# A change to a kernel

A Trainium2 kernel in raw Bass. Each change is traced through the code before it is run; then its result is given, and at the end why.

## The inputs

From the reference program:

~~~python
kernel_name = 'mk_xattn_seq_d4_seqx_r4_9c9aa0'
~~~

The reference program's inputs, by name, type and shape:

~~~text
x: float32 [8, 100, 512]
ctx_2048: float32 [8, 361, 512]
mask_BxS2_ik0: int32 [8, 361]
mask_Bx1xSxS2_ff0: float32 [8, 1, 100, 361]
L0_xattn_q_w: float32 [512, 512]
L0_xattn_q_b: float32 [512]
L0_xattn_kv_w: float32 [512, 1024]
L0_xattn_kv_b: float32 [1024]
L0_xattn_out_w: float32 [512, 512]
L0_xattn_out_b: float32 [512]
L0_xattn_postnorm_w: float32 [512]
L0_xattn_mlp_w1: float32 [512, 2048]
L0_xattn_mlp_b1: float32 [2048]
L0_xattn_mlp_w2: float32 [2048, 512]
L0_xattn_mlp_b2: float32 [512]
L1_xattn_ln1_w: float32 [512]
L1_xattn_ln1_b: float32 [512]
L1_xattn_ln2_w: float32 [512]
L1_xattn_ln2_b: float32 [512]
L1_xattn_maa_x: float32 [512]
L1_xattn_maa_w: float32 [512]
L1_xattn_maa_k: float32 [512]
L1_xattn_maa_v: float32 [512]
L1_xattn_maa_r: float32 [512]
L1_xattn_maa_g: float32 [512]
L1_xattn_maa_w1: float32 [512, 160]
L1_xattn_maa_w2: float32 [5, 32, 512]
L1_xattn_time_decay: float32 [512]
L1_xattn_decay_w1: float32 [512, 64]
L1_xattn_decay_w2: float32 [64, 512]
L1_xattn_faaaa: float32 [32, 16, 1]
L1_xattn_Wr: float32 [512, 512]
L1_xattn_Wk: float32 [512, 512]
L1_xattn_Wv: float32 [512, 512]
L1_xattn_Wg: float32 [512, 512]
L1_xattn_Wo: float32 [512, 512]
L1_xattn_gn_w: float32 [512]
L1_xattn_gn_b: float32 [512]
L1_xattn_fmaa_k: float32 [512]
L1_xattn_fmaa_r: float32 [512]
L1_xattn_fWk: float32 [512, 512]
L1_xattn_fWr: float32 [512, 512]
L1_xattn_fWv: float32 [512, 512]
L2_xattn_ln1_scale: float32 [512]
L2_xattn_ln1_offset: float32 [512]
L2_xattn_wq1: float32 [512, 2048]
L2_xattn_bq1: float32 [2048]
L2_xattn_wk1: float32 [512, 2048]
L2_xattn_bk1: float32 [2048]
L2_xattn_wv1: float32 [512, 2048]
L2_xattn_bv1: float32 [2048]
L2_xattn_wo1: float32 [2048, 512]
L2_xattn_bo1: float32 [512]
L2_xattn_bias_k1: float32 [1, 1, 16, 128]
L2_xattn_bias_v1: float32 [1, 1, 16, 128]
L2_xattn_ln2_scale: float32 [512]
L2_xattn_ln2_offset: float32 [512]
L2_xattn_wq2: float32 [512, 2048]
L2_xattn_bq2: float32 [2048]
L2_xattn_wk2: float32 [512, 2048]
L2_xattn_bk2: float32 [2048]
L2_xattn_wv2: float32 [512, 2048]
L2_xattn_bv2: float32 [2048]
L2_xattn_wo2: float32 [2048, 512]
L2_xattn_bo2: float32 [512]
L2_xattn_bias_k2: float32 [1, 1, 16, 128]
L2_xattn_bias_v2: float32 [1, 1, 16, 128]
L2_xattn_ln_mlp_scale: float32 [512]
L2_xattn_ln_mlp_offset: float32 [512]
L2_xattn_w_fc1: float32 [512, 2048]
L2_xattn_b_fc1: float32 [2048]
L2_xattn_w_fc2: float32 [2048, 512]
L2_xattn_b_fc2: float32 [512]
L3_xattn_Wq: float32 [512, 512]
L3_xattn_bq: float32 [512]
L3_xattn_Wk: float32 [512, 128]
L3_xattn_bk: float32 [128]
L3_xattn_Wv: float32 [512, 128]
L3_xattn_bv: float32 [128]
L3_xattn_Wo: float32 [512, 512]
L3_xattn_bo: float32 [512]
L3_xattn_gamma: float32 [512]
L3_xattn_beta: float32 [512]
~~~

## The kernel

This version passes the check below. Parts that the changes do not touch are left out, as marked.

~~~python
from contextlib import ExitStack
import concourse.bass as bass
from concourse import mybir
F32 = mybir.dt.float32
F32R = mybir.dt.float32r
I32 = mybir.dt.int32
ALU = mybir.AluOpType
ACT = mybir.ActivationFunctionType
AX = mybir.AxisListType
P = 128
B, L, D = 8, 100, 512
S = 361
KT = D // P
HALF = 4 * L
HALVES = B * L // HALF
MASKED = -1e30
# ... lines 17 to 22 left out
class Split:
    def __init__(self, ctx, nc, name, shape, side="left"):
        self.hi = ctx.enter_context(nc.sbuf_tensor(f"{name}_hi", shape, F32R, side=side))
        self.lo = ctx.enter_context(nc.sbuf_tensor(f"{name}_lo", shape, F32R, side=side))
    def round(self, act, cut, value):
        return act.activation(cut(self.hi), value, ACT.Copy)
    def rest(self, dve, cut, value):
        return dve.tensor_tensor(cut(self.lo), value, cut(self.hi).bitcast(F32), ALU.subtract)
# ... lines 31 to 33 left out
        self.hi, self.lo = parts.hi, parts.lo
def product(pe, out, a, b, cut_a, cut_b, start, stop):
    pe.matmul(out, cut_a(a.hi), cut_b(b.hi), start=start, stop=False)
    pe.matmul(out, cut_a(a.hi), cut_b(b.lo), start=False, stop=False)
    return pe.matmul(out, cut_a(a.lo), cut_b(b.hi), start=False, stop=stop)
def at(batch, events, event, back=0):
    return events * (batch + 2 - back) + event + 1
# ... lines 41 to 77 left out
def setup(nc, k, ins, ctx, pre):
    k.ident = ctx.enter_context(nc.sbuf_tensor("ident", [P, P], F32))
# ... lines 80 to 83 left out
    k.X = ctx.enter_context(nc.sbuf_tensor("X", [L, B, D], F32))
# ... lines 85 to 96 left out
    with ExitStack() as own:
# ... lines 98 to 100 left out
        ps_kv = own.enter_context(nc.psum_tensor("ps_kv_b", [P, KT], F32))
        ps = own.enter_context(nc.psum_tensor("ps_setup", [P, len(PARAM_TILES), P], F32))
# ... lines 103 to 114 left out
        def _(dve):
# ... lines 116 to 120 left out
            dve.tensor_copy(k.params[:, tile, first:first + n], ps_kv[:]).then_inc(copied, 1)
# ... lines 122 to 169 left out
        def _(pe):
# ... lines 171 to 175 left out
            for t in range(len(PARAM_TILES)):
                last = pe.transpose(ps[:, t, :], rows[:, t, :], k.ident[:])
            last.then_inc(turned, 1)
def load_tokens_of(sp, k, ins, b):
    whole = 3 * T0
    rest = S - whole
# ... lines 182 to 184 left out
    sp.dma_start(hcat[0:rest, 3, :], context[b, whole:S, :]).then_inc(k.tokens_loaded[b % 2], 16)
    sp.dma_start(hcat[rest:rest + L, 3, :], ins["x"][b]).then_inc(k.tokens_loaded[b % 2], 16)
def layer0_attention(nc, k, ins, ctx, attT):
# ... lines 188 to 216 left out
    BANKS = 2
    number = {tile: n for n, tile in enumerate(started)}
    def sem(name):
        return k.sems.take(name)
    with ExitStack() as own:
# ... lines 222 to 294 left out
        def _(sp):
# ... lines 296 to 298 left out
            def load_mask(b):
                if b:
                    sp.wait_ge(masked, b)
                sp.dma_start(mask_i[:], mask[b:b + 1, :].squeeze(0).partition_broadcast(L)).then_inc(mask_loaded, 16)
# ... lines 303 to 308 left out
            for b in range(B):
# ... lines 310 to 312 left out
                for part, src in (("hi", hT[b % 2].hi), ("lo", hT[b % 2].lo)):
                    sp.dma_start(k.ctxT[part][b].bitcast(F32), src[:, :, 0:S + 1].bitcast(F32)).then_inc(ctxT_stored[b % 2], 16)
# ... lines 315 to 330 left out
        def _(pool):
            k.sems.clear_ended(pool)
            for h in range(HEADS):
# ... lines 334 to 342 left out
                if 0 <= b < B:
                    pool.tensor_tensor(k.Y[:, b, :], k.X[:, b, :], k.out_rows["out_b"][:], ALU.add).then_inc(residual, 1)
# ... lines 345 to 437 left out
        def _(act):
            def evacuate(kind, b, j):
                s, src = b % 2, bank(kind, b, j)
                if kind == "t":
# ... lines 442 to 446 left out
                    hT[s].round(act, lambda y: y[:, j, :], src[:, 0:N0]).then_inc(rounded, 1)
# ... lines 448 to 465 left out
            for t in range(KT):
                act.wait_ge(kv_loaded[t], 16)
                for n, w in enumerate((keys_w, values_w)):
                    w.round(act, lambda y: y[:, t, :], kv_w[t % 2][:, n:2 * D:2]).then_inc(w_rounded, 1)
# ... lines 470 to 474 left out
            for g in range(HEADS + ATTEND):
# ... lines 476 to 488 left out
                if h >= 0 and h % H0 == H0 - 1:
                    b = h // H0
                    act.wait_ge(attended, QUADS * (b + 1))
                    act.activation(attT[:, :, b * L:(b + 1) * L], ps_att[:, 0:QUADS * L].rearrange("p (m l) -> p m l", l=L),
                                   ACT.Copy).then_inc(att_copied, 1)
        @block.vector
        def _(dve):
            def evacuate(kind, b, j):
                s, src = b % 2, bank(kind, b, j)
                if kind == "t":
                    dve.wait_ge(rounded, KT * b + j + 1)
                    hT[s].rest(dve, lambda y: y[:, j, :], src[:, 0:N0]).then_inc(rest_done, 1)
# ... lines 501 to 513 left out
                elif kind == "o":
                    dve.wait_ge(out_done, b + 1)
                    dve.wait_ge(residual, b + 1)
                    dve.tensor_tensor(k.Y[:, b, :], k.Y[:, b, :], src[0:L, :], ALU.add).then_inc(out_added, 1)
# ... lines 518 to 536 left out
            for s in range(2):
                dve.memset(mask_add[s][:, S:S + L], 0.0)
                last = dve.memset(mask_add[s][:, S + L:N0], MASKED)
            last.then_inc(prepared, 1)
            for t in range(KT):
                for n, w in enumerate((keys_w, values_w)):
                    dve.wait_ge(w_rounded, 2 * t + n + 1)
                    w.rest(dve, lambda y: y[:, t, :], kv_w[t % 2][:, n:2 * D:2]).then_inc(w_split, 1)
# ... lines 545 to 572 left out
class Tiles:
# ... lines 574 to 589 left out
        before = self.first[stage] + j - len(self.banks)
# ... lines 591 to 595 left out
    def wait_out(self, eng, stage, tiles=None):
        last = {}
# ... lines 598 to 609 left out
    for half in range(halves):
# ... lines 611 to 629 left out
def round_tiles(act, tiles, stage, split, whole, rounded):
    for j in range(2 * KT):
        half, t = divmod(j, KT)
        tiles.wait_out(act, stage, [j])
        split.round(act, lambda x: half_tokens(x, t, half), half_tokens(whole, t, half)).then_inc(rounded, 1)
def split_tiles(dve, split, whole, rounded):
    for j in range(2 * KT):
        half, t = divmod(j, KT)
# ... lines 638 to 643 left out
def norm_half_dve(dve, k, src, dst, stats, eps, half, n):
    sem = k.stat_sem
    for c in range(4):
        b = 4 * half + c
        last = dve.bn_stats(stats.six[:, b, :], src[:, b, :])
    last.then_inc(sem["summed"], 1)
    dve.wait_ge(sem["summed"], n + 1)
    for c in range(4):
        b = 4 * half + c
        last = dve.bn_aggr(stats.mean_var[:, b, :], stats.six[:, b, :])
    last.then_inc(sem["aggregated"], 1)
    dve.wait_ge(sem["aggregated"], n + 1)
    r = slice(4 * half, 4 * half + 4)
    dve.tensor_scalar(stats.shifted[:, r], stats.mean_var[:, r, 1], eps, None, ALU.add).then_inc(sem["shifted"], 1)
    dve.wait_ge(sem["inverted"], n + 1)
    for c in range(4):
        b = 4 * half + c
        dve.tensor_scalar(dst[:, b, :], src[:, b, :], stats.mean_var[:, b, 0:1], stats.inverse[:, b:b + 1],
                          ALU.subtract, ALU.mult).then_inc(sem["normed"], 1)
# ... lines 663 to 676 left out
def norm_features(nc, k, ctx, name, dst, scale, offset, eps, split=None, state=None, add_row=None, halves=HALVES,
# ... lines 678 to 682 left out
    with ExitStack() as own:
# ... lines 684 to 686 left out
        tiles = Tiles(k, name, psum_banks(nc, own, f"{name}_ps", 8), [("T", halves * KT, "ad")])
# ... lines 688 to 712 left out
        def _(pe):
            turn_tokens(pe, k, tiles, "T", N, lambda b: pe.wait_ge(k.stat_sem["normed"], 4 * n0 + b + 1), halves)
        @block.scalar
        def _(act):
            for j in tiles.mine("a", "T"):
                half, t = divmod(j, KT)
                tiles.wait_filled(act, "T", j)
                act.activation(tile_of(t, half), by_batch(tiles.bank("T", j)[:, 0:HALF]), ACT.Identity,
                               bias=column(k, offset, t), scale=column(k, scale, t)).then_inc(tiles.emptied["a"], 1)
            if split is not None:
                round_tiles(act, tiles, "T", split, dst, rounded)
        @block.vector
        def _(dve):
            for half in range(halves):
                norm_half_dve(dve, k, k.X, N, stats, eps, half, n0 + half)
            for j in tiles.mine("d", "T"):
                half, t = divmod(j, KT)
                tiles.wait_filled(dve, "T", j)
                dve.tensor_scalar(tile_of(t, half), by_batch(tiles.bank("T", j)[:, 0:HALF]), column(k, scale, t),
                                  column(k, offset, t), ALU.mult, ALU.add).then_inc(tiles.emptied["d"], 1)
# ... lines 733 to 760 left out
def mlp(nc, k, ctx, name, hT, w1, w2, bias1, func, first):
# ... lines 762 to 768 left out
    with ExitStack() as own:
        own.callback(k.sems.end_phase)
        up_w = Split(own, nc, f"{name}_up", [P, KT, F_MLP])
        down_w = Split(own, nc, f"{name}_down", [P, FT, D])
        staged = first.staged
        g = [own.enter_context(nc.sbuf_tensor(f"{name}_g{i}", [P, HALF], F32)) for i in range(2)]
        gT = [Split(own, nc, f"{name}_gT{i}", [P, CHUNK, HALF]) for i in range(2)]
# ... lines 776 to 793 left out
        def piece_of(kind, c):
            if kind == "up":
                cols = slice(c * CHUNK * P, (c + 1) * CHUNK * P)
# ... lines 797 to 863 left out
        def _(act):
            def round_piece(kind, c):
# ... lines 866 to 868 left out
                weight.round(act, cut, view(staged[n % STAGES])).then_inc(w_rounded, 1)
            def copy_sums(act, steps):
# ... lines 871 to 873 left out
                for m in range(0, KT, 2):
                    act.activation(staged[m][:, 0:HALF], sums[m][:, 0:HALF], ACT.Copy).then_inc(copied_act, 1)
            round_piece("up", 0)
            for step in range(STEPS):
# ... lines 878 to 882 left out
                for f in range(CHUNK):
# ... lines 884 to 892 left out
                    gT[step % 2].round(act, lambda x: x[:, f, :], g[n % 2][:]).then_inc(g_rounded, 1)
# ... lines 894 to 897 left out
        def _(dve):
            def split_piece(kind, c):
# ... lines 900 to 902 left out
                weight.rest(dve, cut, view(staged[n % STAGES])).then_inc(w_split, 1)
# ... lines 904 to 909 left out
            def add(b):
                dve.wait_ge(token_turned, b + 1)
                x = k.X[:, b, :]
                dve.tensor_tensor(x, x, token_bank(b)[0:L, :], ALU.add).then_inc(added, 1)
            split_piece("up", 0)
            for step in range(STEPS):
# ... lines 916 to 920 left out
                for f in range(CHUNK):
                    n = step * CHUNK + f
                    dve.wait_ge(g_rounded, n + 1)
                    gT[step % 2].rest(dve, lambda x: x[:, f, :], g[n % 2][:]).then_inc(g_split, 1)
                    if half > 0:
                        for b in ADD_AT.get((c, f), ()):
                            add(b)
# ... lines 928 to 930 left out
            for b in range(4, B):
                add(b)
def layer0_output(nc, k, ins, ctx, attT, split, prefetch):
    with ExitStack() as own:
# ... lines 935 to 938 left out
        last = B - 1
# ... lines 940 to 954 left out
        def _(pe):
            for t in range(KT):
                mm = pe.matmul(tiles.bank("out", 0)[0:L, :], attT[:, t, last * L:(last + 1) * L], out_w[:, t, :],
# ... lines 958 to 961 left out
        def _(pool):
            k.sems.clear_ended(pool)
            for half in range(HALVES):
                r = slice(4 * half, 4 * half + 4)
# ... lines 966 to 968 left out
            for b in range(B):
                pool.tensor_tensor(k.X[:, b, :], k.X[:, b, :], mlp_b2[:], ALU.add)
        @block.scalar
        def _(act):
            tiles.wait_out(act, "out")
            act.activation(square[:], Y[:, last, :], ACT.Square, accum_out=sum_squares[:, last:B]).then_inc(squared, 1)
            for j in tiles.mine("a", "hT"):
                tiles.wait_filled(act, "hT", j)
                act.activation(half_tokens(hT, j % KT, j // KT), tiles.bank("hT", j)[:, 0:HALF], ACT.Copy,
# ... lines 978 to 980 left out
        def _(dve):
            for half in range(HALVES):
                r = slice(4 * half, 4 * half + 4)
                if half:
                    tiles.wait_filled(dve, "out", 0)
                    dve.tensor_tensor(Y[:, last, :], Y[:, last, :], tiles.bank("out", 0)[0:L, :], ALU.add
                                      ).then_inc(tiles.emptied["d"], 1)
                    dve.wait_ge(squared, 1)
                dve.tensor_scalar(mean_square[:, r], sum_squares[:, r], 1.0 / D, 1e-6, ALU.mult, ALU.add
                                  ).then_inc(meaned, 1)
                dve.wait_ge(inverted, half + 1)
                for c in range(4):
                    b = 4 * half + c
                    dve.tensor_scalar(Y[:, b, :], Y[:, b, :], inverse[:, b:b + 1], None, ALU.mult
                                      ).then_inc(normed, 1)
            for j in tiles.mine("d", "hT"):
                tiles.wait_filled(dve, "hT", j)
                dve.tensor_scalar(half_tokens(hT, j % KT, j // KT), tiles.bank("hT", j)[:, 0:HALF],
                                  column(k, "L0_xattn_postnorm_w", j % KT), None, ALU.mult
                                  ).then_inc(tiles.emptied["d"], 1)
            split_tiles(dve, split, hT, rounded)
H1, N1 = 32, 16
# ... lines 1003 to 1005 left out
PREV = L + 1
def prev_tokens(t, tile, half, first):
    return t[:, tile, 4 * half:4 * half + 4, first:first + L]
def by_batch(ap):
    return ap.rearrange("p (b l) -> p b l", l=L)
# ... lines 1011 to 1018 left out
def copy_weight(tiles, engine, eng, stage, dst):
    for t in tiles.mine(engine, stage):
        tiles.wait_filled(eng, stage, t)
        if engine == "a":
            eng.activation(dst[:, t, :], tiles.bank(stage, t)[:], ACT.Copy).then_inc(tiles.emptied["a"], 1)
# ... lines 1024 to 1027 left out
        for half in range(HALVES):
# ... lines 1029 to 1036 left out
def layer1_mixing(nc, k, ins, ctx, xa, T):
    with ExitStack() as own:
# ... lines 1039 to 1041 left out
        def sem(name):
            return k.sems.take(name)
# ... lines 1044 to 1091 left out
        def _(pe):
            pe.wait_ge(small, 16)
            for half in range(HALVES):
                for part in range(2):
                    j = 2 * half + part
                    tiles.wait_free(pe, "t", j)
                    for t in range(KT):
                        if j == 0:
                            pe.wait_ge(first_mixed, t + 1)
                        rows = slice(0, P) if part == 0 else slice(P, P + F_MIX)
# ... lines 1102 to 1142 left out
        def _(act):
            for half in range(HALVES):
                for part in range(2):
                    j = 2 * half + part
                    tiles.wait_filled(act, "t", j)
                    dst = t_four if part == 0 else t_last
                    n = P if part == 0 else F_MIX
                    act.activation(dst[:, half * HALF:(half + 1) * HALF], tiles.bank("t", j)[0:n, 0:HALF], ACT.Tanh
                                   ).then_inc(tiles.emptied["a"], 1)
            def finish(n):
                f = BRANCHES[n]
                if f == "w":
# ... lines 1155 to 1159 left out
                    for j in range(2 * KT):
                        m, half = divmod(j, HALVES)
                        tiles.wait_filled(act, "decay2", j)
                        w = prev_tokens(T["w"], m, half, 1)
                        act.activation(w, by_batch(tiles.bank("decay2", j)[:, 0:HALF]), ACT.Exp,
# ... lines 1165 to 1167 left out
                else:
                    for j in range(2 * KT):
                        m, half = divmod(j, HALVES)
                        tiles.wait_filled(act, f"out_{f}", j)
                        act.activation(half_tokens(T[f], m, half), tiles.bank(f"out_{f}", j)[:, 0:HALF],
                                       ACT.Silu if f == "g" else ACT.Copy).then_inc(tiles.emptied["a"], 1)
# ... lines 1174 to 1178 left out
        def _(dve):
            dve.memset(w2[:], 0.0).then_inc(zeroed, 1)
            dve.memset(T["w"][:, :, :, 0], 0.0)
            for t in range(KT):
                dve.tensor_tensor(by_batch(sx[:, t, :]), xa[:, t, :, 0:L], xa[:, t, :, 1:PREV], ALU.subtract
                                  ).then_inc(differed, 1)
            for t in range(KT):
                dve.wait_ge(differed, t + 1)
                dve.scalar_tensor_tensor(by_batch(mixed[0][:, t, :]), by_batch(sx[:, t, :]),
                                         column(k, "L1_xattn_maa_x", t), xa[:, t, :, 1:PREV], ALU.mult, ALU.add
                                         ).then_inc(first_mixed, 1)
            for n, f in enumerate(BRANCHES):
                if f != "w":
                    copy_weight(tiles, "d", dve, f"W{f}", turned[(n - 1) % 2])
                if n == 1:
                    tiles.wait_out(dve, "t")
                for j in range(2 * KT):
                    m, half = divmod(j, HALVES)
                    tiles.wait_filled(dve, f"mix_{f}", j)
                    if n >= 2 and j == 0:
                        back = BRANCHES[n - 2]
                        tiles.wait_filled(dve, "decay1" if back == "w" else f"out_{back}",
                                          (HALVES if back == "w" else 2 * KT) - 1)
                    dve.scalar_tensor_tensor(half_tokens(mixed[(n + 1) % 2], m, half),
                                             tiles.bank(f"mix_{f}", j)[:, 0:HALF], column(k, f"L1_xattn_maa_{f}", m),
                                             half_tokens(sx, m, half), ALU.add, ALU.mult
                                             ).then_inc(tiles.emptied["d"], 1)
        @block.gpsimd
        def _(pool):
            k.sems.clear_ended(pool)
            for n, f in enumerate(BRANCHES):
                for j in range(2 * KT):
                    m, half = divmod(j, HALVES)
                    tiles.wait_out(pool, f"mix_{f}", [j])
                    dst = by_batch(half_tokens(mixed[(n + 1) % 2], m, half))
                    pool.tensor_tensor(dst, dst, prev_tokens(xa, m, half, 1), ALU.add).then_inc(completed, 1)
# ... lines 1215 to 1220 stand in the diff
            return own.enter_context(nc.sbuf_tensor(name, shape, F32))
        def sem(name):
# ... lines 1223 to 1236 stand in the diff
        built = sem("l1s_built")
        spread_dve, spread_act = sem("l1s_spread_dve"), sem("l1s_spread_act")
        blank, gather_built = sem("l1s_gather_blank"), sem("l1s_gather_built")
        spreaded = sem("l1s_spread")
        started = sem("l1s_started")
        keyed = sem("l1s_keyed")
        scanned = sem("l1s_scanned")
        received = sem("l1s_received")
        gathered = sem("l1s_gathered")
        y_copied = sem("l1s_y_copied")
# ... lines 1247 to 1252 stand in the diff
            for b in range(B):
                src = context[b, 2:2 + N1, :].rearrange("r d -> (r d)").rearrange("(k p t) -> p k t", p=P, t=N1)
                with nc.allow_non_contiguous_dma("64-byte rows of the starting state"):
                    sp.dma_start(start[:, :, b, :], src).then_inc(loaded, 16)
            prefetch(sp)
        @block.gpsimd
# ... lines 1259 to 1264 stand in the diff
                last = pool.tensor_copy(gather[:, t, t:P:N1], k.same_head[:, t:P:N1])
            last.then_inc(gather_built, 1)
            pool.sem_inc(received, 2 * N1)
            with pool.Fori(0, KT) as m:
                for t in range(N1):
                    if t == 0:
                        pool.wait_ge(r_copied, at(m, 1, 0))
                    pool.wait_ge(scanned, at(m, N1, t))
                    pool.wait_ge(gathered, at(m, N1, t - GATHER))
                    pool.tensor_tensor(rs[t % GATHER][:], by_batch(r_tile[:]),
                                       state[t % 2][:, :, 0:L], ALU.mult).then_inc(received, 1)
        @block.vector
        def _(dve):
            dve.sem_inc(keyed, 2 * N1)
            dve.sem_inc(scanned, 2 * N1)
            ident = k.ident[:].rearrange("p (h t) -> p h t", t=N1)
            dve.tensor_reduce(rows[:], k.ident[:].rearrange("p (h t) -> p t h", t=N1), AX.X, ALU.add)
            dve.tensor_reduce(k.head_of[:], ident, AX.X, ALU.add).then_inc(built, 1)
            dve.wait_ge(built, 1)
            dve.tensor_copy(k.same_head[:].rearrange("p (h t) -> p h t", t=N1),
# ... lines 1285 to 1291 stand in the diff
            last.then_inc(spread_dve, 1)
            with dve.Fori(0, KT) as m:
# ... lines 1294 to 1305 stand in the diff
                        dve.wait_ge(started, at(m, N1, u))
                        dve.wait_ge(received, at(m, N1, u - 2))
# ... lines 1308 to 1321 stand in the diff
            last.then_inc(spread_act, 1)
            act.wait_ge(loaded, 16 * B)
            with act.Fori(0, KT) as m:
                act.wait_ge(received, at(m, N1, -1))
# ... lines 1326 to 1332 stand in the diff
                               ps_y[:, :, 0:HALF], ACT.Copy).then_inc(y_copied, 1)
        @block.tensor
        def _(pe):
# ... lines 1336 to 1352 stand in the diff
                        u = t - GATHER
                        pe.wait_ge(received, at(m, N1, u))
                        if u == 0:
                            pe.wait_ge(y_copied, at(m, 1, -1))
                        for half in range(HALVES):
                            mm = pe.matmul(ps_y[:, half, 0:HALF], gather[:, u, :],
                                           rs[u % GATHER][:].rearrange("p b l -> p (b l)")[:, half * HALF:(half + 1) * HALF],
                                           start=(u == 0), stop=(u == N1 - 1))
                        mm.then_inc(gathered, 1)
def layer1_output(nc, k, ins, ctx, T, yT, natural, loaded):
    HEADS_P = P // N1
    GROUP_P = P // KT
    with ExitStack() as own:
        own.callback(k.sems.end_phase)
        def sb(name, shape):
            return own.enter_context(nc.sbuf_tensor(name, shape, F32))
        def sem(name):
            return k.sems.take(name)
        turned = sb("Wo_turned", [P, KT, D])
        head_mean = sb("head_mean", [P, P])
        gather_head = sb("gather_head", [P, GROUP_P])
        heads_wide = sb("heads_wide", [P, KT, GROUP_P])
# ... lines 1375 to 1384 left out
        keyed = sem("l1o_keyed")
# ... lines 1386 to 1394 left out
        def group(m):
            return slice(GROUP_P * m, GROUP_P * (m + 1))
        @block.tensor
        def _(pe):
# ... lines 1399 to 1403 left out
            for stage, weights, src, ready in (
                    ("own", k.same_head, own_key, lambda j: pe.wait_ge(keyed, j % KT + 1)),
# ... lines 1406 to 1429 left out
        def _(act):
            copy_weight(tiles, "a", act, "Wo", turned)
            tiles.wait_filled(act, "turn", 0)
            act.activation(spread_head[:], tiles.bank("turn", 0)[:, 0:P], ACT.Copy).then_inc(tiles.emptied["a"], 1)
# ... lines 1434 to 1446 left out
        def _(pool):
# ... lines 1448 to 1450 left out
            for j in range(2 * KT):
                tiles.wait_out(pool, "own", [j])
                pool.tensor_tensor(tile_of(yT, j), tile_of(yT, j), tile_of(square, j), ALU.add).then_inc(added, 1)
            for j in range(2 * KT):
                pool.wait_ge(offset, j + 1)
                pool.tensor_tensor(tile_of(yT, j), tile_of(yT, j), tile_of(T["g"], j), ALU.mult).then_inc(gated, 1)
        @block.vector
        def _(dve):
            dve.tensor_scalar(head_mean[:], k.same_head[:], 1.0 / N1, None, ALU.mult)
            for t in range(KT):
                dve.scalar_tensor_tensor(own_key[:, t, :], T["r"][:, t, :], column(k, "L1_xattn_faaaa", t),
                                         T["k"][:, t, :], ALU.mult, ALU.mult).then_inc(keyed, 1)
            dve.wait_ge(blank, 1)
            dve.tensor_scalar(gather_head[:, 0:HEADS_P], k.head_of[:], 1.0 / N1, None, ALU.mult)
            dve.tensor_copy(heads_wide[:, :, 0:HEADS_P], k.head_of[:].unsqueeze(1).broadcast_to([P, KT, HEADS_P])
                            ).then_inc(built, 1)
            for j in range(2 * KT):
                tiles.wait_filled(dve, "own", j)
                dve.tensor_tensor(tile_of(square, j), tiles.bank("own", j)[:, 0:HALF], tile_of(T["v"], j), ALU.mult
# ... lines 1470 to 1474 left out
            for half in range(HALVES):
                tiles.wait_out(dve, "var", [half])
                dve.reciprocal(inverse[:, half, :], deviation[:, half, :]).then_inc(inverted, 1)
                for m in range(KT):
                    j = half * KT + m
                    tiles.wait_filled(dve, "inv", j)
                    dve.tensor_tensor(tile_of(yT, j), tile_of(yT, j), tiles.bank("inv", j)[:, 0:HALF], ALU.mult
                                      ).then_inc(tiles.emptied["d"], 1)
            for b in range(B):
                tiles.wait_filled(dve, "out", b)
                dve.tensor_tensor(k.X[:, b, :], k.X[:, b, :], tiles.bank("out", b)[0:L, :], ALU.add
                                  ).then_inc(tiles.emptied["d"], 1)
def layer1_channel_mix(nc, k, ins, ctx, xc, natural, loaded):
    with ExitStack() as own:
# ... lines 1489 to 1491 left out
        def sem(name):
            return k.sems.take(name)
# ... lines 1494 to 1532 left out
        def _(pool):
            k.sems.clear_ended(pool)
            for j in range(2 * KT):
                tiles.wait_out(pool, "kk", [j])
                t = half_tokens(kk, j // HALVES, j % HALVES)
                pool.tensor_tensor(t, t, t, ALU.mult).then_inc(squared, 1)
            for b in range(B):
                tiles.wait_out(pool, "out", [b])
                pool.tensor_tensor(k.X[:, b, :], k.X[:, b, :], rr[:, b, :], ALU.add)
        @block.vector
        def _(dve):
            copy = lambda n: copy_weight(tiles, "d", dve, n, turned[n])
            for t in range(KT):
                dve.tensor_tensor(by_batch(sx[:, t, :]), xc[:, t, :, 0:L], xc[:, t, :, 1:PREV], ALU.subtract
# ... lines 1547 to 1549 left out
            for dst, mix in ((xk, "L1_xattn_fmaa_k"), (xr, "L1_xattn_fmaa_r")):
                for t in range(KT):
                    dve.scalar_tensor_tensor(by_batch(dst[:, t, :]), by_batch(sx[:, t, :]), column(k, mix, t),
                                             xc[:, t, :, 1:PREV], ALU.mult, ALU.add).then_inc(mixed, 1)
            copy("fWr")
            copy("fWv")
            for b in range(B):
                tiles.wait_filled(dve, "out", b)
                tiles.wait_out(dve, "rr", [b])
                dve.tensor_tensor(rr[:, b, :], rr[:, b, :], tiles.bank("out", b)[0:L, :], ALU.mult
# ... lines 1560 to 1563 left out
def layer1(nc, k, ins, ctx):
    with ExitStack() as own:
# ... lines 1566 to 1568 left out
        T = {f: sb(f"T_{f}", [P, KT, B * L]) for f in "rkvg"}
        T["w"] = sb("T_w", [P, KT, B, PREV])
        with ExitStack() as inner:
            xa = inner.enter_context(nc.sbuf_tensor("xa", [P, KT, B, PREV], F32))
            norm_features(nc, k, ctx, "ln1", xa, "L1_xattn_ln1_w", "L1_xattn_ln1_b", 1e-5, state=1)
            layer1_mixing(nc, k, ins, ctx, xa, T)
# ... lines 1575 to 1577 left out
        layer1_scan(nc, k, ins, ctx, T, yT, lambda sp: load_outputs(sp, Wo, ins["L1_xattn_Wo"], Wo_loaded))
        layer1_output(nc, k, ins, ctx, T, yT, Wo, Wo_loaded)
    with ExitStack() as own:
        xc = own.enter_context(nc.sbuf_tensor("xc", [P, KT, B, PREV], F32))
# ... lines 1582 to 1600 left out
def rows_of(t):
    return slice(t * P, min((t + 1) * P, ROWS2))
def columns_of(g):
    first, last = GROUPS2[g][0] * P, rows_of(GROUPS2[g][-1]).stop
    at = 0 if g % 2 == 0 else len(GROUPS2[0]) * P
    return slice(first, last), slice(at, at + last - first)
# ... lines 1607 to 1613 left out
class Arena:
# ... lines 1615 to 1618 left out
    def at(self, first, *shape, dt=F32):
        self.n += 1
        return self.nc.alloc_sbuf_tensor_at(f"{self.name}_{self.n}", [P, *shape], dt, offset=self.base + 4 * first)[:]
    def split(self, first, *shape):
# ... lines 1623 to 1626 left out
        parts.hi = self.at(first, *shape, dt=F32R)
        parts.lo = self.at(first + size, *shape, dt=F32R)
        return parts
ARENA2 = 22080
def layer2_attention(nc, k, ins, ctx, A, hraw):
# ... lines 1632 to 1637 left out
    def param(name, half, j=0):
        return column(k, f"L2_xattn_{name}{layer_of(half)}", j)
    scale = DH2 ** -0.5
    with ExitStack() as own:
# ... lines 1642 to 1646 left out
        def sem(name):
            return k.sems.take(f"{name}_layer2")
        Qp = sb("Qp", [P, KT, QUAD, ROWS2])
        W0 = Shared()
        W0.hi, W0.lo = [sb(f"W0_{part}", [P, (KT - 1) * H2 + P], F32R) for part in ("hi", "lo")]
# ... lines 1652 to 1696 left out
        bank = psum_banks(nc, own, "l2a_", 8)
# ... lines 1698 to 1706 left out
        v_rounded = sem("v_rounded2")
        v_split = sem("v_split2")
# ... lines 1709 to 1769 left out
        def _(sp):
# ... lines 1771 to 1773 left out
            def load_qk(half, p):
# ... lines 1775 to 1787 left out
                cols = slice(p * PAIR2, (p + 1) * PAIR2)
# ... lines 1789 to 1823 left out
            for half in range(STEPS):
# ... lines 1825 to 1828 left out
                if half == 0:
# ... lines 1830 to 1834 left out
                    sp.wait_ge(v_split, 1)
# ... lines 1836 to 1875 left out
        def _(pool):
# ... lines 1877 to 1881 left out
            def load_context(b):
# ... lines 1883 to 1895 left out
                for part, dst in (("hi", cT[s].hi), ("lo", cT[s].lo)):
                    pool.dma_start(dst, k.ctxT[part][b % B]).then_inc(ctx_loaded[s], 16)
                pool.wait_ge(ctx_padded, b + 1)
                for n in range(NT2):
                    first = 1 if n == 0 else 0
                    last = T2 if n < NT2 - 1 else T2 - 1
# ... lines 1902 to 1915 left out
            for half in range(STEPS):
                if half:
                    pool.wait_ge(h_made, KT * QUAD * half)
                for i in range(3):
                    last = pool.memset(probs[i][:, N2 - 1:N2], 0.0)
                last.then_inc(padded, 1)
# ... lines 1922 to 2133 left out
        def _(act):
            def round_h(half):
# ... lines 2136 to 2138 left out
                for t in range(KT):
                    act.activation(hT.hi[:, t, :], hraw[:, t, :], ACT.Copy).then_inc(h_hi, 1)
# ... lines 2141 to 2147 left out
            def round_q_w(half, h):
# ... lines 2149 to 2156 left out
                act.activation(Wq[h % 2].hi, staged_q[p % 2][:, :, j * DH2:(j + 1) * DH2], ACT.Copy).then_inc(q_w_hi, 1)
            def round_k_w(half, h):
# ... lines 2159 to 2164 left out
                act.activation(WkT[h % 2].hi, ps_w[h % 2][:], ACT.Copy).then_inc(k_w_hi, 1)
# ... lines 2166 to 2184 left out
            def round_tile(half, i):
# ... lines 2186 to 2193 left out
                act.activation(Qt[i % 2].hi[:, :, 0:rows.stop - rows.start], Qp[:, :, c, rows], ACT.Copy).then_inc(qt_hi, 1)
# ... lines 2195 to 2233 left out
            def round_context(b, n):
# ... lines 2235 to 2238 left out
                act.activation(c_hi[s][0:T2, n, :], c_raw[s][0:T2, n, :], ACT.Copy).then_inc(c_rounded, 1)
            def copy_piece(half, c, g, d):
# ... lines 2241 to 2244 left out
                act.activation(Qp[:, d, c, cols], ps_u[j % 3][:, 0:cols.stop - cols.start], ACT.Copy).then_inc(u_act, 1)
            def round_v_w(half, h):
# ... lines 2247 to 2252 left out
                act.activation(Wv[h % 2].hi, staged_v[p % 2][:, :, j * DH2:(j + 1) * DH2], ACT.Copy).then_inc(v_w_hi, 1)
            def round_o_w(half, h):
# ... lines 2255 to 2258 left out
                act.activation(Wo[h % 2].hi, staged_o[h % 2], ACT.Copy).then_inc(o_w_hi, 1)
# ... lines 2260 to 2280 left out
            act.activation(v_hi[0:H2], v_rows[0:H2, :, 2, :], ACT.Copy).then_inc(v_rounded, 1)
            for half in range(STEPS):
# ... lines 2283 to 2294 left out
                if half % HALVES == 0:
                    act.wait_ge(w0_reduced, H2 * (half // HALVES + 1))
                    act.activation(W0.hi[:, 0:KT * H2], W0_whole[:].rearrange("p k h -> p (k h)"), ACT.Copy).then_inc(w0_hi, 1)
# ... lines 2298 to 2305 left out
                act.activation(s0[:], ps_u[2][:, 0:QUAD * TILES2], ACT.Copy).then_inc(s0_ready, 1)
# ... lines 2307 to 2346 left out
        def _(dve):
# ... lines 2348 to 2362 left out
            def split_queries(half, h):
                dve.wait_ge(q_hi, H2 * half + h + 1)
                dve.scalar_tensor_tensor(q[h % 2].lo, ps_q[h % 2][:, 0:HALF], param("bq", half, h),
                                         q[h % 2].hi.bitcast(F32), ALU.add, ALU.subtract).then_inc(q_lo, 1)
            def copy_turned(half, h):
                H = H2 * half + h
                for m in range(1, KT, 2):
                    dve.wait_ge(qp_done, KT * H + m + 1)
                    dve.tensor_scalar(head_columns(Qp, h)[:, m], ps_p[m][:, 0:HALF].rearrange("p (b q) -> p b q", q=L),
                                      scale, None, ALU.mult).then_inc(qp_dve, 1)
            def reduce_w0(half, h):
                dve.wait_ge(w0_made, H2 * (half // HALVES) + h + 1)
                dve.tensor_reduce(W0_whole[:, :, h], product0[:], AX.X, ALU.add).then_inc(w0_reduced, 1)
# ... lines 2376 to 2396 left out
            def divide(half, i):
# ... lines 2398 to 2404 left out
                dve.tensor_scalar(x, x, inverse[0:rows, i:i + 1], None, ALU.mult).then_inc(scaled, 1)
# ... lines 2406 to 2437 left out
            def split_values(half, h):
                dve.wait_ge(o_hi, H2 * half + h + 1)
                dve.scalar_tensor_tensor(o[h % 2].lo, ps_o[h % 2][:, 0:HALF], param("bv", half, h),
                                         o[h % 2].hi.bitcast(F32), ALU.add, ALU.subtract).then_inc(o_lo, 1)
            def sum_next(half):
# ... lines 2443 to 2445 left out
                for c in range(QUAD):
                    last = dve.bn_stats(next_six[0:L, c, :], k.X[:, first_batch(half + 1) + c, :])
                last.then_inc(next_summed, 1)
            def shift_next(half):
                dve.wait_ge(next_summed, half + 1)
                for c in range(QUAD):
                    last = dve.bn_aggr(next_mean_var[0:L, c, :], next_six[0:L, c, :])
                last.then_inc(next_aggregated, 1)
                dve.wait_ge(next_aggregated, half + 1)
                dve.tensor_scalar(next_shifted[0:L], next_mean_var[0:L, :, 1], 1e-5, None, ALU.add).then_inc(next_ready, 1)
            def norm_next(half, c):
# ... lines 2457 to 2460 left out
                dve.tensor_scalar(next_rows[c % 2][0:L], k.X[:, first_batch(half + 1) + c, :], next_mean_var[0:L, c, 0:1],
                                  next_inverse[0:L, c:c + 1], ALU.subtract, ALU.mult).then_inc(next_normed, 1)
# ... lines 2463 to 2474 left out
            dve.wait_ge(v_rounded, 1)
            dve.tensor_tensor(v_lo[0:H2], v_rows[0:H2, :, 2, :], v_hi[0:H2].bitcast(F32), ALU.subtract).then_inc(v_split, 1)
            for half in range(STEPS):
# ... lines 2478 to 2532 left out
                for m in range(1, KT, 2):
                    dve.tensor_scalar(outT[:, m, :], ps_out[m][:, 0:HALF], param("bo", half, m), None, ALU.add).then_inc(out_dve, 1)
                for c in range(QUAD):
                    dve.wait_ge(token_turned, QUAD * half + c + 1)
                    x = k.X[:, first_batch(half) + c, :]
                    dve.tensor_tensor(x, x, ps_token[c][0:L, :], ALU.add).then_inc(added, 1)
def layer2(nc, k, ins, ctx):
# ... lines 2540 to 2544 left out
    with ExitStack() as own:
        hT = Split(own, nc, "l2_hTm", [P, KT, B * L])
        first = FirstPieces(nc, own, "l2mlp", ins["L2_xattn_w_fc1"], ins["L2_xattn_w_fc2"])
        with ExitStack() as inner:
            whole = inner.enter_context(nc.sbuf_tensor("l2_whole_m", [P, KT, B * L], F32))
# ... lines 2550 to 2557 left out
class Batch3:
# ... lines 2559 to 2561 left out
        sem = nc.alloc_semaphore
# ... lines 2563 to 2566 left out
        self.cT_parts = [sb(f"cT3_{part}", [P, KT, S]) for part in ("hi", "lo")]
# ... lines 2568 to 2580 left out
    def load_context(self, sp, k, b):
        for dst, part in zip(self.cT_parts, ("hi", "lo")):
            sp.dma_start(dst[:], k.ctxT[part][b][:, :, 0:S].bitcast(F32)).then_inc(self.cT_loaded, 16)
# ... lines 2584 to 2589 left out
    def spread_queries(self, pool, queries, b, m):
        rows = slice(R3 * m, R3 * (m + 1))
        for block_, part in enumerate((queries.hi, queries.hi, queries.lo)):
# ... lines 2593 to 2595 left out
            pool.tensor_tensor(
# ... lines 2597 to 2599 left out
                ALU.mult).then_inc(self.headed, 1)
# ... lines 2601 to 2605 left out
        mm = pe.matmul(bank[:, 0:N3], self.Wk[:, t, :], self.cT[b % 2][:, t, :], start=(t == 0), stop=(t == KT - 1))
# ... lines 2607 to 2609 left out
        j, half = divmod(piece, 2)
# ... lines 2611 to 2623 left out
    def round_keys(self, act, b):
        act.wait_ge(self.keys_copied, b + 1)
        act.activation(self.keys_hi[:], self.keysT[:], ACT.Copy).then_inc(self.keys_rounded, 1)
# ... lines 2627 to 2637 left out
    def copy_values(self, dve, bank, b, e):
# ... lines 2639 to 2642 left out
        for j in range(NT3):
            last = dve.tensor_tensor(self.values[b % 2][:, j, :, e, e * DH3:(e + 1) * DH3], src[:, j, :, e, :],
                                     bias[:, :, e, :], ALU.add)
        if e == 1:
            last.then_inc(self.values_copied, 1)
EARLY3 = 2
def layer3_queries(nc, k, ins, ctx, queries, batch):
    with ExitStack() as own:
# ... lines 2651 to 2656 left out
        bank = psum_banks(nc, own, "l3q_work", 1)[0]
# ... lines 2658 to 2672 left out
        def _(pool):
            k.sems.clear_ended(pool)
            for s in range(2):
# ... lines 2676 to 2678 left out
                last = pool.memset(batch.mask_add[s][:, S:N3], MASKED)
            last.then_inc(batch.padded, 1)
# ... lines 2681 to 2727 left out
        def _(dve):
# ... lines 2729 to 2734 left out
            dve.tensor_scalar(batch.head_rows[:], k.head_of[:], DH3 ** -0.5, None, ALU.mult).then_inc(batch.rows_ready, 1)
# ... lines 2736 to 2755 left out
def layer3_attention(nc, k, ins, ctx, queries, batch, attT, later):
    BLOCKS = 3
    PAIRS = KV3 // 2
    R = 2 * DH3
# ... lines 2760 to 2765 left out
    PIECES = 2 * NT3
# ... lines 2767 to 2776 left out
    with ExitStack() as own:
# ... lines 2778 to 2780 left out
        def sem(name):
            return k.sems.take(name)
# ... lines 2783 to 2837 left out
        def _(pe):
# ... lines 2839 to 2857 left out
            def attend(b, e, piece):
                j, part = divmod(piece, 2)
# ... lines 2860 to 2891 left out
        def _(act):
            for h in range(HEADS + TURN):
# ... lines 2894 to 2898 left out
                if x >= 0 and x % 2 == 0:
# ... lines 2900 to 2902 left out
                    act.activation(probsT_of(x), ps_turned[x % 2][0:T3, 0:NT3 * L].rearrange("p (j l) -> p j l", j=NT3),
                                   ACT.Copy).then_inc(copied_act, 1)
# ... lines 2905 to 2913 left out
        def _(dve):
# ... lines 2915 to 2922 left out
            for h in range(HEADS + DIVIDE + 2 * Q3):
                b, x = divmod(h, H3)
                if h < HEADS:
# ... lines 2926 to 2930 left out
                    dve.tensor_tensor_reduce(probs[h % PROBS][:], ps_scores[h % SCORES][0:L, 0:N3], mask_add[b % 2][:],
                                             -1.0, 3e38, ALU.add, ALU.min, neg_max[:, x:x + 1]).then_inc(shifted, 1)
# ... lines 2933 to 2948 left out
def layer3_output(nc, k, ins, ctx, attT, out, later):
    with ExitStack() as own:
# ... lines 2951 to 2953 left out
        def sem(name):
            return k.sems.take(name)
# ... lines 2956 to 2978 left out
        def _(pool):
            k.sems.clear_ended(pool)
            pool.wait_ge(loaded, LOADS * 16)
            for b in range(B):
                pool.tensor_tensor(Y[:, b, :], k.X[:, b, :], rows["bo"][:], ALU.add).then_inc(residual, 1)
            for half in range(HALVES):
                invert_half_pool(pool, k, stats, half, n0 + half)
                for c in range(4):
                    b = 4 * half + c
                    pool.wait_ge(scaled, b + 1)
                    pool.tensor_tensor(Y[:, b, :], Y[:, b, :], rows["beta"][:], ALU.add).then_inc(offset, 1)
        @block.vector
        def _(dve):
            for half in range(HALVES):
# ... lines 2993 to 3000 left out
                for c in range(4):
                    b = 4 * half + c
                    dve.wait_ge(k.stat_sem["normed"], 4 * n0 + b + 1)
                    dve.tensor_tensor(Y[:, b, :], Y[:, b, :], rows["gamma"][:], ALU.mult).then_inc(scaled, 1)
# ... lines 3005 to 3060 left out
~~~

## The check

Each version is built for the chip and then run in the instruction-level simulator with its race detector on. The run must end, and the outputs must be finite and agree with the reference within bounds. A version can fail by a data race, a semaphore race, a deadlock, NaN or inf, wrong values, a read of memory that it has not written, or a refusal by the build. The simulator fills memory that was never written with NaN and refuses most reads of bytes that still belong to an earlier tile.

## Change 1, to the kernel above

~~~diff
--- before.py
+++ after.py
@@ -1215,6 +1215,10 @@
 def layer1_scan(nc, k, ins, ctx, T, yT, prefetch):
     context = ins["ctx_2048"]
     GATHER = 4
+    BANKS = [0, 1, 2] * 5 + [1]
+    PIECES = (slice(0, 512), slice(512, B * PREV))
+    def last_in_banks(t):
+        return max(u for u in range(t - N1, t) if BANKS[u % N1] == BANKS[t])
     with ExitStack() as own:
         own.callback(k.sems.end_phase)
         def sb(name, shape):
@@ -1223,14 +1227,13 @@
             return k.sems.take(name)
         start = sb("start_state", [P, KT, B, N1])
         spread = own.enter_context(nc.sbuf_tensor("spread", [P, N1, P], F32R))
-        v = Split(own, nc, "v_split", [P, KT, B * L])
+        v = Split(own, nc, "v_split", [P, KT, B, PREV])
         gather = sb("gather", [P, N1, P])
         rows = sb("row_in_head", [P, N1])
         state = [sb(f"state{i}", [P, B, PREV]) for i in range(2)]
         rs = [sb(f"rs{i}", [P, B, L]) for i in range(GATHER)]
         r_tile = sb("r_tile", [P, B * L])
-        ps_v = own.enter_context(nc.psum_tensor("ps_v", [P, HALVES, 512], F32))
-        ps_kv = [own.enter_context(nc.psum_tensor(f"ps_kv{i}", [P, 1024], F32)) for i in range(2)]
+        ps_kv = [own.enter_context(nc.psum_tensor(f"ps_kv{i}", [P, 1024], F32)) for i in range(3)]
         kv = [t[:, 0:B * PREV].rearrange("p (b l) -> p b l", l=PREV) for t in ps_kv]
         ps_y = own.enter_context(nc.psum_tensor("ps_y", [P, HALVES, 512], F32))
         loaded = sem("l1s_loaded")
@@ -1247,6 +1250,7 @@
         r_copied = sem("l1s_r_copied")
         v_rounded = sem("l1s_v_rounded")
         v_split = sem("l1s_v_split")
+        v_padded = sem("l1s_v_padded")
         block = own.enter_context(nc.Block())
         @block.sync
         def _(sp):
@@ -1259,6 +1263,9 @@
         def _(pool):
             k.sems.clear_ended(pool)
             pool.memset(gather[:], 0.0).then_inc(blank, 1)
+            for part in (v.hi, v.lo):
+                last = pool.memset(part[:, :, :, 0].bitcast(F32), 0.0)
+            last.then_inc(v_padded, 1)
             pool.wait_ge(blank, 1)
             pool.wait_ge(built, 2)
             for t in range(N1):
@@ -1285,7 +1292,7 @@
                             k.head_of[:].unsqueeze(2).broadcast_to([P, P // N1, N1])).then_inc(built, 1)
             for t in range(KT):
                 dve.wait_ge(v_rounded, t + 1)
-                v.rest(dve, lambda x: x[:, t, :], T["v"][:, t, :]).then_inc(v_split, 1)
+                v.rest(dve, lambda x: x[:, t, :, 1:PREV], by_batch(T["v"][:, t, :])).then_inc(v_split, 1)
             dve.wait_ge(built, 2)
             for t in range(0, N1, 2):
                 last = dve.tensor_scalar(spread[:, t, :], k.same_head[:], rows[:, t:t + 1], None, ALU.mult)
@@ -1294,12 +1301,9 @@
                 for t in range(N1 + 1):
                     if t < N1:
                         dve.wait_ge(spreaded, at(m, N1, t))
-                        dve.wait_ge(scanned, at(m, N1, t - 2))
-                        dve.tensor_tensor(
-                            kv[t % 2][:, :, 1:PREV].rearrange("p (h b) l -> p h b l", h=HALVES),
-                            ps_v[:, :, 0:HALF].rearrange("p h (b l) -> p h b l", l=L),
-                            T["k"][:, bass.ds(m, 1), :].squeeze(1).rearrange("p (h b l) -> p h b l", h=HALVES, l=L),
-                            ALU.mult).then_inc(keyed, 1)
+                        spread_v = kv[BANKS[t]][:, :, 1:PREV]
+                        dve.tensor_tensor(spread_v, spread_v, by_batch(T["k"][:, bass.ds(m, 1), :].squeeze(1)),
+                                          ALU.mult).then_inc(keyed, 1)
                     if t > 0:
                         u = t - 1
                         dve.wait_ge(keyed, at(m, N1, u))
@@ -1308,14 +1312,14 @@
                         dve.tensor_tensor_scan(
                             state[u % 2][:].rearrange("p b l -> p (b l)"),
                             T["w"][:, bass.ds(m, 1), :, :].squeeze(1).rearrange("p b l -> p (b l)"),
-                            ps_kv[u % 2][:, 0:B * PREV], 0.0, ALU.mult, ALU.add).then_inc(scanned, 1)
+                            ps_kv[BANKS[u]][:, 0:B * PREV], 0.0, ALU.mult, ALU.add).then_inc(scanned, 1)
         @block.scalar
         def _(act):
             act.sem_inc(started, 2 * N1)
             act.sem_inc(y_copied, 2)
             act.sem_inc(r_copied, 2)
             for t in range(KT):
-                v.round(act, lambda x: x[:, t, :], T["v"][:, t, :]).then_inc(v_rounded, 1)
+                v.round(act, lambda x: x[:, t, :, 1:PREV], by_batch(T["v"][:, t, :])).then_inc(v_rounded, 1)
             act.wait_ge(built, 2)
             for t in range(1, N1, 2):
                 last = act.activation(spread[:, t, :], k.same_head[:], ACT.Copy, scale=rows[:, t:t + 1])
@@ -1326,7 +1330,7 @@
                 act.activation(r_tile[:], T["r"][:, bass.ds(m, 1), :].squeeze(1), ACT.Copy).then_inc(r_copied, 1)
                 for t in range(N1):
                     act.wait_ge(keyed, at(m, N1, t))
-                    act.activation(kv[t % 2][:, :, 0], start[:, bass.ds(m, 1), :, t].squeeze(1), ACT.Copy
+                    act.activation(kv[BANKS[t]][:, :, 0], start[:, bass.ds(m, 1), :, t].squeeze(1), ACT.Copy
                                    ).then_inc(started, 1)
                 act.wait_ge(gathered, at(m, N1, N1 - 1))
                 act.activation(yT[:, bass.ds(m, 1), :].squeeze(1).rearrange("p (h n) -> p h n", h=HALVES),
@@ -1336,17 +1340,19 @@
             pe.sem_inc(spreaded, 2 * N1)
             pe.sem_inc(gathered, 2 * N1)
             pe.wait_ge(v_split, KT)
+            pe.wait_ge(v_padded, 1)
             pe.wait_ge(spread_dve, 1)
             pe.wait_ge(spread_act, 1)
             pe.wait_ge(gather_built, 1)
             with pe.Fori(0, KT) as m:
                 for t in range(N1 + GATHER):
                     if t < N1:
-                        pe.wait_ge(keyed, at(m, N1, t - 1))
+                        pe.wait_ge(scanned, at(m, N1, last_in_banks(t)))
                         for part in (v.hi, v.lo):
-                            for half in range(HALVES):
-                                mm = pe.matmul(ps_v[:, half, 0:HALF], spread[:, t, :],
-                                               part[:, bass.ds(m, 1), half * HALF:(half + 1) * HALF].squeeze(1),
+                            flat = part[:].rearrange("p m b l -> p m (b l)")
+                            for piece in PIECES:
+                                mm = pe.matmul(ps_kv[BANKS[t]][:, piece], spread[:, t, :],
+                                               flat[:, bass.ds(m, 1), piece].squeeze(1),
                                                start=(part is v.hi), stop=(part is v.lo))
                         mm.then_inc(spreaded, 1)
                     if t >= GATHER:
~~~

### Trace

1. Hunks in order.
 - `BANKS`, `PIECES`, `last_in_banks`: new index tables for PSUM slots and column pieces.
 - Allocations: `v` grows from [P,4,800] to [P,4,8,101] in both halves; `ps_v` (2 banks) goes and `ps_kv` gets a third 2-bank tensor.
 - Semaphore `v_padded` is new.
 - Pool: two memsets of column 0 of `v.hi` and `v.lo`, with one increment.
 - DVE: `rest` writes columns 1:101. The multiply works in place in `kv[BANKS[t]]`, without its `scanned` wait. The scan reads `ps_kv[BANKS[u]]`.
 - ACT: `round` writes columns 1:101, and the starting state goes to `kv[BANKS[t]]`.
 - PE: waits `v_padded`, waits `scanned` in place of `keyed`, and writes `ps_kv` directly in pieces 0:512 and 512:808.

2. PSUM space. Before: 2 + 2·2 + 2 = 8 banks. After: 3·2 + 2 = 8 banks. Each `ps_kv` is 1024 fp32 = 4 KiB. Piece 0:512 fills the first 2 KiB bank exactly, and 512:808 is 296 columns of the second. The Trainium skill's PSUM page limits a matmul to one bank and 512 columns; both pieces fit. SBUF grows by 2·4·8·4 = 256 bytes per partition. The whole total cannot be formed from the printed lines, and this growth is small.

3. Does `BANKS` index well? `[0,1,2]*5 + [1]` has 16 entries: t=0..14 cycle 0,1,2, and t=15 gives 1. Neighbours: 12→0, 13→1, 14→2, 15→1, next 0→0. No two neighbouring steps share a slot, also across the turn of `m`. Steps 13 and 15 share slot 1 at distance two; every other reuse is at distance three or four.

4. `last_in_banks` by hand.
 - t=0 (slot 0): -1→15 is 1, -2→14 is 2, -3→13 is 1, -4→12 is 0, so -4.
 - t=1 (slot 1): 0 is slot 0, -1→15 is 1, so -1.
 - t=2: -2 (step 14).
 - t=3: 0. t=8: 5. t=15: 14 is 2, 13 is 1, so 13.
 Each is the latest earlier user. The range is never empty.

5. PE wait values. `at(m,16,u)` = 16(m+2)+u+1. At m=0: t=0 wants 29, t=1 wants 32, t=2 wants 31; `dve.sem_inc(scanned, 2 * N1)` supplies 32. t=3 wants 33, which is scan 0. t=15 wants 46, scan 13. At m=1, t=0 wants 45 (scan 12 of m=0), t=1 wants 48 (scan 15). At m=3, t=15 wants 94, and the final count is 32+64=96. All increments of `scanned` come from DVE, in order, so a value has one meaning.

6. Is a slot free when PE overwrites it? Readers and writers of slot use u are the PE matmuls, the multiply (`keyed`), the ACT column write (`started`), and the scan. The scan waits `keyed, at(m, N1, u)` and `started, at(m, N1, u)` before its own increment. So `scanned(u)` follows all of them, and the PE wait closes overwriting.

7. Removed DVE wait on `scanned(t-2)`. It guarded the DVE write into `kv[t%2]`. The multiply now waits `spreaded(t)`, whose matmul waited for the previous user's scan. The order survives through PE. The multiply to scan order on the same engine is held by the `keyed` wait, which the skill demands for a same-engine read after write.

8. Removed PE wait on `keyed(t-1)`. It guarded `ps_v`, which no longer exists. `spread` and `v` are written only before the loop, so no other access hung on it.

9. Bank conflict: can two engines touch one bank together? After `keyed(t)`, ACT writes column 0 of slot BANKS[t], in both banks. DVE meanwhile runs scan t-1 and then multiply t+1, both other slots by step 3; scan t waits for `started`. PE may be writing t+1 or t+2. For t=13, t+2=15 shares slot 1 but waits `scanned(13)`. For t=15, next t=0 is slot 0 and next t=1 waits scan 15. During multiply t, PE can be at t+1 or t+2, guarded alike. `ps_y` is in banks of its own, with `y_copied` and `gathered` unchanged. No pair is left open.

10. Deadlock? PE at t=15 waits scan 13. DVE runs scan 13 in its trip t=14, after multiply 14, which needs only `spreaded(14)`. Scan 13 wants `received(11)`, so Pool needs `gathered(7)`, which PE issues in trip 11. That comes before trip 15. PE trips 16 to 19 want `received(12..15)`; scan 15 is in DVE trip 16 and wants `received(13)`, which wants `gathered(9)`, PE trip 13. Next m, t=1 wants scan 15, already implied by `received(15)` in PE trip 19. First trips: t=0,1,2 start on the 32. In trip 3 PE wants scan 0, which DVE does in trip 1 with `spreaded(1)` available and `received(-2)` from the 32. No cycle.

11. Accumulation. Order is hi piece 0 (start), hi piece 1 (start), lo piece 0, lo piece 1. The two pieces lie in different banks, so the second start clears nothing of the first, per the PSUM page's zero region. The next use of a slot starts with `start=True` on both, so DVE's and ACT's writes there leave no residue. `spreaded` is on the last matmul, and matmuls finish in program order.

12. Are all moving bytes written? Columns 1:101 of `v.hi` come from ACT and of `v.lo` from DVE; `pe.wait_ge(v_split, KT)` covers both, since each `rest` waited on its `v_rounded`. Column 0 of both comes from the Pool memsets. The increment sits on the second memset; each Pool core runs its own share in order and completion needs all eight, so the first is done too. `pe.wait_ge(v_padded, 1)` closes it. Pool's columns are disjoint from those ACT and DVE write.

13. Values. PE puts spread v in column 1+l of batch b, at 101·b+1+l, and 0 in column 0. The multiply takes `T["k"]` as [P,8,100] against [P,8,100]. Column 0 then gets `start`, and the scan's w column 0 is 0 from the mixing phase's memset, so each batch restarts from its state. Same arithmetic as before.

14. Operand rules. The multiply has one PSUM input and one SBUF input, with fp32 output to PSUM: legal. The scan likewise has one PSUM input. Pool touches SBUF only. `flat` merges b and l contiguously, so the moving operand is one run. Column 0 is memset through a strided `bitcast(F32)` of equal element size; zero is exact in either format. Whether the builder objects to an F32 writer of an F32R matmul operand is not shown and the skill does not say.

15. Weighing. The slots, counts and pads all close on printed lines. The riskiest new access is PE's write of t=15 into slot 1, only two steps after step 13, closed by `pe.wait_ge(scanned, at(m, N1, last_in_banks(t)))`. What remains is the builder's view of the bitcast memset and the semaphore pool's size. The forecast is that it passes.

Verdict before the run: it passes the check (chance of passing: 84 in 100).

### Result

The version passed the check. It also gave the right result on a Trainium2 chip.

## Why change 1 passed

A near version failed with a data race:

~~~text
PsumBankConflict: PSUM bank conflict (core 0): DVE READ(ps_kv0) and the earlier Activation WRITE(ps_kv0) both use PSUM bank 0, partitions 0-31, and nothing orders them: the earlier instruction is Activation instruction #508 and engine DVE is only synchronized with Activation instructions through #506.
Prior Instruction I-8478 : ACT Activation out=[dt.float32@ps_kv0_set:[[1024, 128], [101, 8]]] in=[dt.float32@start_state_set:R[Activation_tmp_8476][[512, 128], [16, 8]], 0, 1, 0] func=ActivationFunctionType.Copy  update:S[l1s_started]++1
[cut]
~~~

From that version to this one:

~~~diff
--- before.py
+++ after.py
@@ -1330,5 +1330,5 @@
                 act.activation(r_tile[:], T["r"][:, bass.ds(m, 1), :].squeeze(1), ACT.Copy).then_inc(r_copied, 1)
                 for t in range(N1):
-                    act.wait_ge(spreaded, at(m, N1, t))
+                    act.wait_ge(keyed, at(m, N1, t))
                     act.activation(kv[BANKS[t]][:, :, 0], start[:, bass.ds(m, 1), :, t].squeeze(1), ACT.Copy
                                    ).then_inc(started, 1)
~~~

The easiest place to break is the pair of accesses around the in-place multiply. DVE now reads and writes `kv[BANKS[t]][:, :, 1:PREV]`, while ACT puts the starting state into `kv[BANKS[t]][:, :, 0]`. The columns are disjoint, but the PSUM banks are the same. The Trainium skill's PSUM page says that two engines in one bank and quadrant collide even at different addresses.

`act.wait_ge(keyed, at(m, N1, t))` keeps them apart: ACT writes only after multiply t has completed, and scan t waits for `started` in turn.

The near version differs only there: ACT waited for `spreaded`, which is also all that multiply t waits for, so ACT and DVE could be in the slot together. The message names a DVE read of `ps_kv0` against an earlier ACT write in bank 0, #508, with DVE synchronized only through #506. The DVE instruction is not printed; it is likely the multiply of the same step, since the scan waits for that step's `started`.

PE's return to a slot is held by `pe.wait_ge(scanned, at(m, N1, last_in_banks(t)))`, because that scan follows both the multiply and the column write.

The trace in hindsight. Step 9 decided it: "After `keyed(t)`, ACT writes column 0", with DVE then only in other slots until the scan. Step 6 closes the reuse of a slot by PE.

Step 3 is false in "every other reuse is at distance three or four". Step 15 of one trip and step 1 of the next share slot 1 at distance two as well, as step 4 itself shows: t=1 gives -1. Steps 5 and 9 use the right wait there (48, scan 15), so the verdict is unharmed.

The result settles the doubts of steps 14 and 15: the builder accepts the bitcast memset, and the semaphores suffice. The right result on the chip is reported too.

To carry over. When an elementwise step is moved to work in place in a PSUM tensor that another engine also fills in other columns of the same bank, and the elementwise step itself waits only for the matmul before it, check that the second engine waits for the completed elementwise step and not for that matmul, since the bank is what must be kept apart.
